# A change to a kernel

A Trainium2 kernel in raw Bass. Each change is traced through the code before it is run; then its result is given, and at the end why.

## The inputs

The reference program's inputs, by name, type and shape:

~~~text
x: float32 [8, 512, 512]
ctx_2048: float32 [8, 64, 512]
mask_BxS2_ik0: int32 [8, 64]
g_xattn: float32 [1]
g_ffn: float32 [1]
L0_xattn_Wq: float32 [512, 512]
L0_xattn_bq: float32 [512]
L0_xattn_Wk: float32 [512, 512]
L0_xattn_bk: float32 [512]
L0_xattn_Wv: float32 [512, 512]
L0_xattn_bv: float32 [512]
L0_xattn_Wo: float32 [512, 512]
L0_xattn_bo: float32 [512]
L0_xattn_ln_gamma: float32 [512]
L0_xattn_ln_beta: float32 [512]
L0_xattn_residual_scale: float32 []
L0_ffn_gate_w: float32 [2048, 512]
L0_ffn_gate_b: float32 [2048]
L0_ffn_val_w: float32 [2048, 512]
L0_ffn_val_b: float32 [2048]
L0_ffn_out_w: float32 [512, 2048]
L0_ffn_out_b: float32 [512]
~~~

## The kernel

This version passes the check below. Parts that the changes do not touch are left out, as marked.

~~~python
import math
from contextlib import ExitStack
import concourse.bass as bass
from concourse import mybir
F32 = mybir.dt.float32
F16 = mybir.dt.float16
BF16 = mybir.dt.bfloat16
I32 = mybir.dt.int32
ALU = mybir.AluOpType
ACT = mybir.ActivationFunctionType
AX = mybir.AxisListType.X
P = 128
# ... lines 13 to 24 left out
GROUP_OF_PART = (0, 2, 3)
# ... lines 26 to 35 stand in the diff
    T = ctx_in.shape[1]
    F = gate_w.shape[0]
    NH = 16
    HD = D // NH
    KC = D // P
    FC = F // P
    NT = S // P
    CW = 512
    NCH = F // CW
    HPC = P // HD
    NPAIR = NH // 2
# ... lines 47 to 50 left out
    with es:
        es.enter_context(nc.allow_non_contiguous_dma(reason="small tables"))
        def sb(name, shape, dt=F32):
# ... lines 54 to 61 stand in the diff
        ternary = sb("ternary", [P, 3 * KC * F], F16)
# ... lines 63 to 77 left out
        def room(n, k=1):
            return arena[:, n * KC * D:(n + k) * KC * D]
        gs = room(0, 2).rearrange("p (t f) -> p t f", t=2)
        probs = room(4, 2).rearrange("p (j s) -> p j s", j=NPAIR)
        q_parts = room(6).bitcast(F16).rearrange("p (j s) -> p j s", j=NPAIR)
        def high_low(n):
            both = room(n).bitcast(F16).rearrange("p (two k s) -> p two k s", two=2, k=KC)
# ... lines 85 to 94 stand in the diff
        hid16 = room(2)[:, 2 * D:].bitcast(F16)
        y_part = room(3)[:, 0:2 * D].rearrange("p (t d) -> p t d", t=2)
# ... lines 97 to 120 left out
        outb_b = sb("outb_b", [P, D])
        kcur = sb("kcur", [P, 2 * NPAIR, 2 * T], F16)
        vcur = sb("vcur", [P, NPAIR, 2 * HD + 2])
# ... lines 124 to 130 stand in the diff
        ones = sb("ones", [P, P])
# ... lines 132 to 167 left out
        xscale = sb("xscale", [P, NT])
# ... lines 169 to 176 left out
        psG, psV, psA = bank[0:2], bank[2:4], bank[4:6]
        psT, psO = bank[6], bank[7]
# ... lines 179 to 182 left out
        def low(ap):
            return ap.bitcast(F16).rearrange("p (n two) -> p n two", two=2)[:, :, 0]
# ... lines 185 to 212 left out
        s_met_sp, s_met_dve, s_met_pool = (sem(f"{e}_waits_met") for e in ("sync", "vector", "pool"))
        s_amax1 = sem("largest_of_partitions")
        s_amax = sem("largest_of_all")
        s_vmax = sem("largest_values")
        s_up = sem("scale_to_float16_ready")
        xa_loaded = [per_row(f"xa{i}_loaded", 16 * NT // 2) for i in range(2)]
# ... lines 219 to 224 left out
        ve1 = per_row("ln1_var_eps", NT)
# ... lines 226 to 234 stand in the diff
        ql_ready = per_row("query_low_ready", KC)
        sc_done = per_row("scores_product", NPAIR)
        p_ready = per_row("exp_ready", NPAIR)
        p_clip = per_row("exp_bounded", NPAIR // 2)
# ... lines 239 to 247 stand in the diff
        ln_ag = per_row("ln23_mean_var", 2 * NT)
# ... lines 249 to 261 left out
        res_ready = per_row("resid_ready", NT)
# ... lines 263 to 278 left out
        iT_ready = per_row("inverse_rows_ready", NT)
        y_ready = per_row("y_ready", NT)
        y_stored = [per_row(f"y_stored{t}", 16) for t in range(NT)]
        def wait(eng, signal, row, n):
            value = signal.count(row, n)
            if isinstance(value, int) and value <= 0:
                return
            eng.wait_ge(signal.sem, value)
        def wait_alone(eng, met, signal, row, n):
            wait(eng, signal, row, n)
            eng.sem_inc(met, 1)
# ... lines 290 to 295 left out
        def ahead(row, t, n):
            return row + (t + n) // NT, (t + n) % NT
# ... lines 298 to 311 left out
        def _(sp):
# ... lines 313 to 316 left out
            def load_w(n, c):
                w = (gate_w, val_w, out_w)[n]
                per = w.shape[0] // P // W_CHUNKS
                sp.dma_start(raw_w[n][c].rearrange("p (r n) -> p r n", r=per),
# ... lines 321 to 327 stand in the diff
                for i in range(HPC):
# ... lines 329 to 333 left out
            def residual_x(row, t):
                last, u = ahead(row, t, -2)
                wait_alone(sp, s_met_sp, x1_ready, last, u + 1)
                sp.dma_start(xres[:, t % 2, :], x[row, t * P:(t + 1) * P, :]).then_inc(xt_loaded[t % 2].sem, 16)
            def hidden_T(row, t):
                last, u = ahead(row, t, -2)
                wait_alone(sp, s_met_sp, o_done, last, u + 1)
                for h in range(2):
# ... lines 342 to 352 stand in the diff
                        if b is FIRST and t == 3:
                            sp.wait_ge(s_bo, 1)
                        residual_x(a, t - 2)
                    if t == 0 and att:
                        if b is not FIRST:
                            load_keys(a)
                        wait_alone(sp, s_met_sp, pv_done, a - 1, NT)
# ... lines 360 to 367 left out
                    if b is FIRST and t == 3:
                        sp.wait_ge(s_wabs, 3 * W_CHUNKS - 1)
                        sp.dma_start(valb_b[:, :], bcast(val_b, F)).then_inc(s_vbias, 16)
                        sp.wait_ge(s_wtr, 2 * W_GROUPS)
# ... lines 372 to 379 stand in the diff
            sp.dma_start(blocks(ctx_raw), ctx_in.rearrange("b t d -> (b t) d")
                         .rearrange("(r p) n -> p r n", p=P)).then_inc(s_ctx, 16)
            for dst, src, s in ((wk_raw, Wk, s_wk), (wv_raw, Wv, s_wv), (wq_raw, Wq, s_wq), (wo_raw, Wo, s_wo)):
                if s is s_wv:
                    for t in range(2):
                        sp.dma_start(xa[:, t, :], x[0, t * P:(t + 1) * P, :]).then_inc(xa_loaded[t].sem, 16)
# ... lines 386 to 400 left out
            for i in GROUP_OF_PART:
# ... lines 402 to 408 stand in the diff
            sp.wait_ge(s_pe, N_ACT)
            load_w(1, 1)
            load_w(1, 2)
# ... lines 412 to 418 stand in the diff
                             bias_dram[i:i + 1, :].to_broadcast([PARTS, F])).then_inc(s_brow, 16)
# ... lines 420 to 434 left out
        def _(pool):
# ... lines 436 to 449 left out
            G.memset(vcur[:], 0.0).then_inc(s_zero, 1)
            pool.wait_ge(s_zero, 1)
            for e in range(2):
                G.memset(vcur[e * T:(e + 1) * T, :, 2 * HD + e:2 * HD + e + 1], 1.0).then_inc(s_zero, 1)
# ... lines 454 to 458 left out
            def root(row, t, k):
                wait(pool, ln_ve, row, 2 * t + k + 1)
                G.tensor_tensor(rstd[:, 1 + k, t:t + 1], var_e[:, 1 + k, t:t + 1], minus_half[:],
                                ALU.pow).then_inc(ln_rs.sem, 1)
            def update_start(row, t):
# ... lines 464 to 471 stand in the diff
                whole, left = inv[:, 0:1], inv[:, 1:2]
                G.tensor_scalar(whole, inv_deq[:], xr[:, t:t + 1], None, ALU.mult).then_inc(iv_ready.sem, 1)
                wait(pool, iv_ready, row, t + 1)
                for j in range(PARTS):
                    src = left if j else whole
                    G.tensor_tensor(inv_cols[:, t % 2, j:PARTS * PARTS:PARTS], ones_p[:],
                                    src.to_broadcast([P, PARTS]), ALU.mult).then_inc(iv_part.sem, 1)
                    if j < PARTS - 1:
# ... lines 480 to 485 stand in the diff
                G.tensor_tensor(resid[:, t, :], x1, outb_b[:], ALU.add).then_inc(res_ready.sem, 1)
# ... lines 487 to 492 stand in the diff
                    wait(pool, p_ready, a - 1, NPAIR)
                    G.tensor_copy(scur[:, 0:1], att_scale[:, bass.ds(a, 1)])
                    G.tensor_copy(scur[:, 1:2], att_bias[:, bass.ds(a, 1)]).then_inc(mask_set.sem, 1)
                for t in range(NT):
                    update = att if t == NT - 1 else ffn
                    if update:
                        update_start(*ahead(b, t, 1))
                    if pre and (b is not FIRST or t):
# ... lines 501 to 508 stand in the diff
                                       bass.bass_isa.ReduceOp.max).then_inc(s_amax, 1)
            def bias_to_parts():
                pool.wait_ge(s_bias, 16)
                for i in range(PARTS):
                    if i:
                        pool.wait_ge(s_bleft, i)
                    G.tensor_copy(bias_cut[:, i, :], bias_left[:]).then_inc(s_bpart, 1)
                    if i < PARTS - 1:
                        pool.wait_ge(s_bpart, i + 1)
                        G.tensor_tensor(bias_left[:], bias_left[:], bias_cut[:, i, :],
                                        ALU.subtract).then_inc(s_bleft, 1)
# ... lines 520 to 541 left out
        def _(act):
# ... lines 543 to 558 left out
            def norm(row, t):
# ... lines 560 to 569 stand in the diff
                    if ffn and not prev and (t, n) == (1, 0):
                        act.wait_ge(s_wtr, 2 * W_GROUPS + 2)
                    wait(act, g_done, b, NCH * t + n + 1)
                    A.activation(gs[:, t % 2, n * CW:(n + 1) * CW], psG[n % 2], ACT.Silu,
                                 scale=dequant[:, t, 0:1]).then_inc(silu_done.sem, 1)
                def quant(row, t):
                    wait(act, hs_ready, row, t + 1)
                    for h in range(2):
                        cols = slice(h * F // 2, (h + 1) * F // 2)
# ... lines 579 to 588 stand in the diff
                    A.copy(inv_rows[:, t % 2, :], psT[:, 2 * P:3 * P]).then_inc(iT_ready.sem, 1)
                def result(row, t):
# ... lines 591 to 593 left out
                    A.activation(y_part[:, t % 2, :], psO, ACT.Identity,
                                 scale=oscale[:, t:t + 1]).then_inc(ys_ready.sem, 1)
                def hidden_codes(row, t, h):
                    cols = slice(h * F // 2, (h + 1) * F // 2)
                    if h == 0:
                        last, u = ahead(row, t, -1)
                        wait(act, hidT_loaded, last, 16 * 2 * (u + 1))
# ... lines 601 to 605 left out
                def query(m):
                    wait(act, q_done, a, m + 1)
                    if b is FIRST and m == 0:
                        act.wait_ge(s_vmax, 1)
# ... lines 610 to 616 stand in the diff
                    A.activation(whole, psA[(m + 1) % 2][:], ACT.Identity, scale=down_q[:, 0:1],
                                 bias=bq_c[:, m:m + 1]).then_inc(qT_ready.sem, 1)
                    wait(act, qT_ready, a, m + 1)
                    A.copy(q_parts[0:P // 2, 2 * m, :], whole[0:P // 2, :])
                    A.copy(q_parts[P // 2:, 2 * m + 1, :], whole[P // 2:, :]).then_inc(qh_ready.sem, 1)
                def exps(js):
                    for j in js:
                        wait(act, sc_done, a, j + 1)
# ... lines 625 to 635 stand in the diff
                    attend = att and t == 2
                    update = att if t == NT - 1 else ffn
                    for n in range(NCH):
                        if n == NCH - 1 and t == 0 and update:
                            round_input(*ahead(b, t, 1))
# ... lines 641 to 647 stand in the diff
                            query(n)
                        if b is FIRST and t == 0 and n == 1:
# ... lines 650 to 670 left out
                    if att and t == 1:
# ... lines 672 to 676 left out
                        if b is FIRST:
                            norm(c, t)
# ... lines 679 to 685 stand in the diff
                        weight_copy(1, W_GROUPS - 1)
                    if update:
# ... lines 688 to 707 left out
            def copies(first, dst):
                for k in range(KC):
                    act.wait_ge(s_pe, first + k + 1)
                    A.copy(dst[:, k, :], bank[(first + k) % SETUP_BANKS]).then_inc(s_free_act, 1)
            def highs(n, hi):
                act.wait_ge(s_up, n + 1)
                for k in range(KC):
                    i = N_ACT + n * KC + k
                    act.wait_ge(s_pe, i + 1)
                    A.activation(hi[:, k, :], bank[i % SETUP_BANKS], ACT.Identity,
                                 scale=up[:, n:n + 1]).then_inc(s_hi, 1)
            for n, dst in enumerate((wkT, wvT, ctxT_all)):
                copies(n * KC, dst)
# ... lines 721 to 738 stand in the diff
            act.wait_ge(s_up, 4)
            A.activation(k_cut[:, 0, :], kT_all, ACT.Identity, scale=up[:, 3:4]).then_inc(s_khi, 1)
# ... lines 741 to 744 left out
        def _(dve):
            V = nc.vector
            step = [0]
            def then(ins):
                step[0] += 1
                ins.then_inc(s_step, 1)
# ... lines 751 to 806 left out
            def q_low(row, m):
                wait(dve, qh_ready, row, m + 1)
                one, other = slice(0, P // 2), slice(P // 2, P)
                whole = q_whole[:, m % 2, :]
# ... lines 811 to 821 stand in the diff
                    part = gs[:, t % 2, n * CW:(n + 1) * CW]
# ... lines 823 to 848 left out
                def statistics(update, pre, row, t, tx):
                    n = 2 * t + 1
                    if update:
                        wait(dve, wo_done, row, t + 1)
                        V.bn_stats(stats[:, t, 1, :], psA[0]).then_inc(ln_stat.sem, 1)
# ... lines 854 to 864 left out
# ... lines 865 to 878 stand in the diff
                    n = 2 * t + 2
                    wait(dve, x1_ready, row, t + 1)
                    V.bn_stats(stats[:, t, 2, :], x1).then_inc(ln_stat.sem, 1)
# ... lines 882 to 885 left out
                def input_scale(row, t):
                    last, u = ahead(row, t, -1)
                    wait(dve, xq_ready, last, u + 1)
                    V.tensor_scalar(x1c, x1, mv[:, t, 2, 0:1], None, ALU.subtract).then_inc(xc_ready.sem, 1)
# ... lines 890 to 902 left out
                def bound(i):
                    wait(dve, p_ready, a, 2 * i + 2)
                    both = probs[:, 2 * i:2 * i + 2, :]
                    V.tensor_scalar(both, both, EXP_HI, EXP_LO, ALU.min, ALU.max).then_inc(p_clip.sem, 1)
                def attention_out(t):
                    sums = psPV_first if b is FIRST and t % 2 else psPV
                    wait(dve, pv_done, a, t + 1)
# ... lines 910 to 926 stand in the diff
                    update = att if t == NT - 1 else ffn
                    down = prev if t == 0 else ffn
# ... lines 929 to 935 left out
                    for n in range(NCH):
# ... lines 937 to 962 left out
                        if n == 0:
                            if update:
                                new_x(*nxt)
                            if pre and not early:
# ... lines 967 to 974 stand in the diff
                            if update and not (att and t == 2):
# ... lines 976 to 994 left out
                    if b is FIRST and t == 0:
# ... lines 996 to 1003 stand in the diff
# ... lines 1004 to 1006 left out
                    if out_w_now and t == 0:
# ... lines 1008 to 1015 stand in the diff
                        for i in range(NPAIR // 2):
# ... lines 1017 to 1053 left out
            def lows(n, hi, lo):
                for k in range(KC):
                    i = n * KC + k
                    dve.wait_ge(s_hi, i + 1)
                    V.scalar_tensor_tensor(out=lo[:, k, :], in0=bank[(N_ACT + i) % SETUP_BANKS],
                                           scalar=up[:, n:n + 1], in1=hi[:, k, :], op0=ALU.mult,
                                           op1=ALU.subtract).then_inc(s_free_dve, 1)
# ... lines 1061 to 1065 left out
            largest(1, s_wo, wo_raw)
# ... lines 1067 to 1075 stand in the diff
            dve.wait_ge(s_tanh, 1)
# ... lines 1077 to 1086 left out
            V.tensor_scalar(amax1[:, 2:3], bq_max[:], 1.0 / D, amax1[:, 0:1], ALU.mult, ALU.max).then_inc(s_amax1, 1)
            for t in range(2, NT):
                x_shift(0, t)
            for i in range(0, N_KV, 2):
                src = kv_raw[:, (i // 2 + 1) % 2, :]
                for e in range(2):
# ... lines 1093 to 1096 left out
                    if i < KC:
                        ins = V.tensor_scalar(part, ps, bk_c[:, m:m + 1], None, ALU.add)
                    else:
# ... lines 1100 to 1108 stand in the diff
                    then(V.tensor_scalar(down_s[:], amax[:, 2:3], amax[:, 3:4], 2.0 * D, ALU.mult, ALU.mult))
# ... lines 1110 to 1144 left out
        def _(pe):
# ... lines 1146 to 1149 left out
            def weight_transpose(n, g):
# ... lines 1151 to 1160 left out
                for i in range(8):
                    if n < 2:
                        k, r = g // 2, 8 * (g % 2) + i
                        per = FC // W_CHUNKS
                        src = low(raw_w[n][r // per])[:, (r % per) * D + k * P:(r % per) * D + (k + 1) * P]
                    else:
                        k, r = 8 * (g % 2) + i, g // 2
# ... lines 1168 to 1180 stand in the diff
                def gate_val(t, i):
                    n = NCH * t + i + 1
                    cols = slice(i * CW, (i + 1) * CW)
                    if i == 0:
                        wait(pe, xqT_ready, b, t + 1)
                        wait(pe, iT_ready, b, t + 1)
                        if t == 0 and not prev:
                            pe.wait_ge(s_brow, 16 * PARTS)
                    for ps, w, done, used in ((psG[i % 2], wg, g_done, silu_done),
# ... lines 1190 to 1192 left out
                        for k in range(KC):
                            ins = M.matmul(ps[:], xqT[:, t % 2, k, :], w[:, k, cols], start=(k == 0),
                                           stop=(w is wv and k == KC - 1))
                        if w is wg:
                            ins = M.matmul(ps[:], inv_rows[:, t % 2, :], bias_parts[:, cols],
                                           start=False, stop=True)
# ... lines 1199 to 1205 stand in the diff
                    M.matmul(psT[:, 2 * P:3 * P], inv_cols[:, t % 2, :], eye_b16[:],
                             start=True, stop=True).then_inc(xq_tr.sem, 1)
                def down(row, t, chunks):
                    if 0 in chunks:
                        last, u = ahead(row, t, -1)
                        wait(pe, ys_ready, last, u + 1)
                        wait(pe, hidT_loaded, row, 16 * 2 * (t + 1))
                    for k in chunks:
                        ins = M.matmul(psO[:], hidT[t % 2][:, k, :], wo2[:, k, :], start=(k == 0), stop=(k == FC - 1))
                    if FC - 1 in chunks:
                        ins.then_inc(o_done.sem, 1)
                def products(ps, pairs):
                    for n, (lhsT, rhs) in enumerate(pairs):
                        if b is FIRST and rhs is bo:
                            pe.wait_ge(s_bo, 1)
# ... lines 1221 to 1228 stand in the diff
                        wait(pe, qT_ready, a, m - 1)
                    cols = slice(m * P, (m + 1) * P)
                    products(psA[(m + 1) % 2], [(w[:, k, cols], h[:, k, :]) for k in range(KC)
                                                for w, h in ((wq_hi, hT_hi), (wq_hi, hT_lo), (wq_lo, hT_hi))]
                             ).then_inc(q_done.sem, 1)
                def scores(j):
# ... lines 1235 to 1242 stand in the diff
                        wait(pe, p_ready, a, j - 1)
                    M.matmul(psA[(j + 1) % 2][:], kcur[:, j, :], q_parts[:, j, :], start=True, stop=False)
                    M.matmul(psA[(j + 1) % 2][:], kcur[:, NPAIR + j, :], q_parts[:, j, :],
                             start=False, stop=True).then_inc(sc_done.sem, 1)
# ... lines 1247 to 1254 stand in the diff
                        wait(pe, c_ready, a, t)
                    elif t == 1:
                        pe.wait_ge(s_wcopy, W_GROUPS)
                    else:
                        wait(pe, c_ready, a, t - 1)
                    sums = psPV_first if b is FIRST and t % 2 else psPV
                    for j in range(NPAIR):
                        for e in range(2):
                            half_rows = slice(e * T, (e + 1) * T)
                            ins = M.matmul(sums[half_rows, j, 0:2 * HD + 2],
# ... lines 1265 to 1284 stand in the diff
                             + [(ones_b16[:], bo)]).then_inc(wo_done.sem, 1)
                out_w_now = ffn and not prev
                for t in range(NT):
                    nxt, last = ahead(b, t, 1), ahead(b, t, -1)
                    update = att if t == NT - 1 else ffn
                    finish = prev if t == 0 else ffn
                    attend = att and t == 2
                    if ffn and t == NT - 1:
                        gate_val(t, 0)
                    if update:
                        if t == 1 and att:
                            wait(pe, qT_ready, a, KC)
                        if t == 3:
                            wait(pe, c_ready, a, NT)
# ... lines 1299 to 1303 left out
                    for i in range(NCH):
                        if ffn and (t < NT - 1 or i):
                            gate_val(t, i)
                        if attend:
# ... lines 1308 to 1315 stand in the diff
                            query(i)
                        if out_w_now and t == 0 and i == NCH - 1:
                            weight_transpose(2, 0)
                        if b is FIRST and t == 0:
                            if i == 2:
                                pe.wait_ge(s_free_dve, N_QO + N_KV)
                            for g in ((), (), (0, 1), range(2, W_GROUPS))[i]:
# ... lines 1323 to 1329 stand in the diff
                                weight_transpose(2, g)
                    if att and t == 1:
                        if out_w_now:
                            pe.wait_ge(s_wcopy, 3 * W_GROUPS)
                        for j in range(NPAIR):
                            scores(j)
                            if finish and j in BETWEEN_SCORES:
                                down(*last, BETWEEN_SCORES[j])
                    if finish and not (att and t == 1):
# ... lines 1339 to 1355 stand in the diff
                    if att and t == 1 and ffn:
                        wait(pe, p_ready, a, NPAIR)
# ... lines 1358 to 1365 stand in the diff
                n = n_pe[0]
# ... lines 1367 to 1383 left out
            def projected(lhsT, rhs):
                def write(ps):
                    for k in range(KC):
                        ins = M.matmul(ps[:], lhsT(k), rhs(k), start=(k == 0), stop=(k == KC - 1))
                    return ins
                return write
            transposes(wk_raw, s_wk, 16)
# ... lines 1391 to 1404 stand in the diff
                    weight_total(0)
# ... lines 1406 to 1408 left out
FIRST = -1
W_CHUNKS = 4
# ... lines 1411 to 1432 left out
~~~

## The check

Each version is built for the chip and then run in the instruction-level simulator with its race detector on. The run must end, and the outputs must be finite and agree with the reference within bounds. A version can fail by a data race, a semaphore race, a deadlock, NaN or inf, wrong values, a read of memory that it has not written, or a refusal by the build. The simulator fills memory that was never written with NaN and refuses most reads of bytes that still belong to an earlier tile.

## Change 1, to the kernel above

~~~diff
--- before.py
+++ after.py
@@ -26,10 +26,10 @@
 EXP_HI, EXP_LO = math.exp(CLIP), math.exp(-CLIP)
 ROUND = 12582912.0 + 0x6600
 class Signal:
-    def __init__(self, sem, per):
-        self.sem, self.per = sem, per
+    def __init__(self, sem, per, first=0):
+        self.sem, self.per, self.first = sem, per, first
     def count(self, row, n):
-        return row * self.per + n
+        return (row - self.first) * self.per + n
 def build(nc, x, ctx_in, mask, g_x, g_f, Wq, bq, Wk, bk, Wv, bv, Wo, bo, ln_g, ln_b, res_scale,
           gate_w, gate_b, val_w, val_b, out_w, out_b, out):
     B, S, D = x.shape
@@ -54,8 +54,8 @@
             return es.enter_context(nc.sbuf_tensor(name, shape, dt))
         def sem(name):
             return es.enter_context(nc.semaphore(name))
-        def per_row(name, per):
-            return Signal(sem(name), per)
+        def per_row(name, per, first=0):
+            return Signal(sem(name), per, first)
         k_dram = nc.dram_tensor("k_scratch", [P, 2 * KC, B, T], F16, kind="Internal").ap()
         bias_dram = nc.dram_tensor("bias_scratch", [PARTS, F], BF16, kind="Internal").ap()
         v_dram = nc.dram_tensor("v_scratch", [BT, D], F32, kind="Internal").ap()
@@ -85,10 +85,11 @@
             return both[:, 0], both[:, 1]
         cT_hi, cT_lo = high_low(7)
         hT_hi, hT_lo = high_low(8)
+        cT_both, hT_both = (room(n).bitcast(F16).rearrange("p (k s) -> p k s", k=2 * KC) for n in (7, 8))
         resid = room(9).rearrange("p (t d) -> p t d", t=NT)
         xa = room(10)[:, 0:2 * D].rearrange("p (t d) -> p t d", t=2)
         xres = room(10)[:, 2 * D:].rearrange("p (t d) -> p t d", t=2)
-        xq32 = room(11)[:, 0:2 * D].rearrange("p (t d) -> p t d", t=2)
+        xq32 = room(11)[:, 0:D]
         c_tok = room(11)[:, 2 * D:].rearrange("p (t d) -> p t d", t=2)
         q_whole = c_tok
         hidT = [r.bitcast(F16).rearrange("p (k n) -> p k n", k=FC) for r in (room(2)[:, 0:2 * D], room(3)[:, 2 * D:])]
@@ -124,7 +125,8 @@
         den_inv = sb("den_inv", [P, NT, NH])
         delta = sb("delta", [P, D])
         x1_both = sb("x1_both", [P, 2 * D])
-        x1, x1c = x1_both[:, 0:D], x1_both[:, D:]
+        x1, x1c = delta[:], x1_both[:, D:]
+        both16 = [r.bitcast(F16) for r in (room(11)[:, D:2 * D], x1_both[:, 0:D])]
         xqT = sb("xqT", [P, 2, KC, P], F16)
         eye = sb("eye", [P, P])
         eye16 = sb("eye16", [P, P], F16)
@@ -226,9 +228,10 @@
         rs1 = per_row("ln1_rstd", NT)
         sh1 = per_row("ln1_shift", NT)
         h_ready = per_row("ln1_out", NT)
-        h_tr = per_row("h_transposed", NT)
-        hi_ready = per_row("hT_high_ready", NT)
-        lo_ready = per_row("hT_low_ready", NT)
+        s_h0_tr, s_h0_hi, s_h0_lo = sem("first_h_transposed"), sem("first_hT_high_ready"), sem("first_hT_low_ready")
+        hi_ready = per_row("h_high_ready", NT, 1)
+        lo_ready = per_row("h_low_ready", NT, 1)
+        hT_loaded = per_row("hT_loaded", 16 * NT, 1)
         q_done = per_row("q_product", KC)
         qT_ready = per_row("qT_ready", KC)
         qh_ready = per_row("query_high_ready", KC)
@@ -239,9 +242,9 @@
         pv_done = per_row("pv_product", NT)
         den_ready = per_row("denominators_inverse", NT)
         c_ready = per_row("attention_output", NT)
-        c_tr = per_row("attention_output_transposed", NT)
-        ch_ready = per_row("cT_high_ready", NT)
-        cl_ready = per_row("cT_low_ready", NT)
+        ch_ready = per_row("attention_output_high_ready", NT)
+        cl_ready = per_row("attention_output_low_ready", NT)
+        cT_loaded = [per_row(f"cT{i}_loaded", 16 * NT // 2) for i in range(2)]
         wo_done = per_row("wo_product", NT)
         d_ready = per_row("delta_ready", NT)
         ln_stat = per_row("ln23_stats", 2 * NT)
@@ -321,7 +324,7 @@
                              rows_of(w, c, per)).then_inc(s_wt[n][c], 16)
             def normed_x(row, t):
                 last, u = ahead(row, t, -2)
-                wait_alone(sp, s_met_sp, h_tr, last, u + 1)
+                wait_alone(sp, s_met_sp, lo_ready, last, u + 1)
                 sp.dma_start(xa[:, t % 2, :], x[row, t * P:(t + 1) * P, :]).then_inc(xa_loaded[t % 2].sem, 16)
             def load_keys(row):
                 wait_alone(sp, s_met_sp, sc_done, row - 1, NPAIR)
@@ -342,11 +345,22 @@
                     wait_alone(sp, s_met_sp, h16_ready, row, 2 * t + h + 1)
                     sp.dma_start_transpose(hidT[t % 2][:, h * FC // 2:(h + 1) * FC // 2, :],
                                            hid16[:, h * F // 2:(h + 1) * F // 2]).then_inc(hidT_loaded.sem, 16)
+            def h_T(row, t):
+                if t == 0:
+                    wait_alone(sp, s_met_sp, q_done, row - 1, KC)
+                wait_alone(sp, s_met_sp, lo_ready, row, t + 1)
+                sp.dma_start_transpose(hT_both[:, :, t * P:(t + 1) * P], both16[0]).then_inc(hT_loaded.sem, 16)
+            def c_T(row, t):
+                if t == 0:
+                    wait_alone(sp, s_met_sp, wo_done, row - 1, NT)
+                wait_alone(sp, s_met_sp, cl_ready, row, t + 1)
+                sp.dma_start_transpose(cT_both[:, :, t * P:(t + 1) * P], both16[t % 2]).then_inc(cT_loaded[t % 2].sem, 16)
             def body(b, prev, ffn, att, pre):
                 a, c = b + 1, b + 2
                 for t in range(NT):
-                    if pre and (b is not FIRST or t >= 2):
-                        normed_x(c, t)
+                    if pre and b is not FIRST and t == 0:
+                        for u in range(2):
+                            normed_x(c, u)
                     if t < 2 and ffn:
                         residual_x(b, t + 2)
                     if t >= 2 and att:
@@ -372,8 +386,17 @@
                         load_w(2, W_CHUNKS - 1)
                     if prev if t == 0 else ffn:
                         hidden_T(*ahead(b, t, -1))
+                    if pre and t in (1, 2):
+                        normed_x(c, t + 1)
                     if prev if t < 2 else ffn:
                         store(*ahead(b, t, -2))
+                    if att and t == 2:
+                        for u in range(NT):
+                            c_T(a, u)
+                    if pre and t == 3:
+                        h_T(c, 2)
+                    if pre and t != 2:
+                        h_T(c, t)
             def store(b, t):
                 wait_alone(sp, s_met_sp, y_ready, b, t + 1)
                 sp.dma_start(out[b, t * P:(t + 1) * P, :], resid[:, t, :]).then_inc(y_stored[t].sem, 16)
@@ -402,7 +425,8 @@
                 sp.dma_start(bo_left[GROUP * i:GROUP * i + 1, :],
                              bo.rearrange("(a n) -> a n", a=1)).then_inc(s_bol, 16)
             for t in range(2, NT):
-                normed_x(0, t)
+                sp.wait_ge(s_h0_tr, t - 1)
+                sp.dma_start(xa[:, t % 2, :], x[0, t * P:(t + 1) * P, :]).then_inc(xa_loaded[t % 2].sem, 16)
             for c in range(W_CHUNKS):
                 load_w(0, c)
             load_w(1, 0)
@@ -412,7 +436,8 @@
             sp.wait_ge(s_bpart, PARTS)
             sp.dma_start(bias_dram.rearrange("j (p c) -> p j c", p=P), bias_cut[:, :, :]).then_inc(s_bst, 16)
             for t in range(2):
-                normed_x(1, t)
+                sp.wait_ge(s_h0_tr, t + 3)
+                sp.dma_start(xa[:, t, :], x[1, t * P:(t + 1) * P, :]).then_inc(xa_loaded[t].sem, 16)
             sp.wait_ge(s_bst, 16)
             for i in range(PARTS):
                 sp.dma_start(bias_parts[PARTS * i:PARTS * (i + 1), :],
@@ -464,8 +489,7 @@
                 wait(pool, xt_loaded[t % 2], row, 16 * (t // 2 + 1))
                 G.tensor_tensor(xres[:, t % 2, :], xres[:, t % 2, :], beta_b[:], ALU.add).then_inc(xres_ready.sem, 1)
                 root(row, t, 0)
-            def update_rest(row, t):
-                root(row, t, 1)
+            def update_inverse(row, t):
                 last, u = ahead(row, t, -2)
                 wait_alone(pool, s_met_pool, xq_tr, last, u + 1)
                 wait_alone(pool, s_met_pool, xr_ready, row, t + 1)
@@ -480,6 +504,7 @@
                         wait(pool, iv_part, row, PARTS * t + j + 1)
                         G.tensor_tensor(left, src, inv_cols[:, t % 2, j:j + 1], ALU.subtract).then_inc(iv_left.sem, 1)
                         wait(pool, iv_left, row, (PARTS - 1) * t + j + 1)
+            def update_resid(row, t):
                 wait(pool, y_stored[t], row - 1, 16)
                 if row is FIRST + 1 and t == 0:
                     pool.wait_ge(s_wtr, 2 * W_GROUPS)
@@ -487,6 +512,14 @@
             def result(row, t):
                 wait(pool, ys_ready, row, t + 1)
                 G.tensor_tensor(resid[:, t, :], resid[:, t, :], y_part[:, t % 2, :], ALU.add).then_inc(y_ready.sem, 1)
+            def h_low(row, t):
+                wait(pool, hi_ready, row, t + 1)
+                G.tensor_tensor(both16[0][:, D:], xa[:, t % 2, :], both16[0][:, 0:D],
+                                ALU.subtract).then_inc(lo_ready.sem, 1)
+            def c_low(row, t):
+                wait(pool, ch_ready, row, t + 1)
+                G.tensor_tensor(both16[t % 2][:, D:], c_tok[:, t % 2, :], both16[t % 2][:, 0:D],
+                                ALU.subtract).then_inc(cl_ready.sem, 1)
             def body(b, prev, ffn, att, pre):
                 a, c = b + 1, b + 2
                 if att:
@@ -501,8 +534,25 @@
                         ln1_root(c, t)
                     if prev if t < 2 else ffn:
                         result(*ahead(b, t, -2))
+                    attend = att and t == 2
+                    if attend:
+                        c_low(a, 0)
+                    if pre and t == 3:
+                        h_low(c, 2)
                     if update:
-                        update_rest(*ahead(b, t, 1))
+                        root(*ahead(b, t, 1), 1)
+                    if attend:
+                        c_low(a, 1)
+                    if update:
+                        update_inverse(*ahead(b, t, 1))
+                    if attend:
+                        c_low(a, 2)
+                    if update:
+                        update_resid(*ahead(b, t, 1))
+                    if attend:
+                        c_low(a, 3)
+                    if pre and t != 2:
+                        h_low(c, t)
             def largest_of_all(n):
                 pool.wait_ge(s_amax1, n + 1)
                 G.partition_all_reduce(amax[:, n:n + 1], amax1[:, n:n + 1], P,
@@ -560,10 +610,20 @@
                 wait(act, sh1, row, t + 1)
                 A.activation(xa[:, t % 2, :], xa[:, t % 2, :], ACT.Identity, scale=rstd[:, 0, t:t + 1],
                              bias=shift1[:, t:t + 1]).then_inc(h_ready.sem, 1)
+            def first_h_high(t):
+                act.wait_ge(s_h0_tr, t + 1)
+                A.copy(hT_hi[:, :, t * P:(t + 1) * P],
+                       psA[1].rearrange("p (k n) -> p k n", k=KC)).then_inc(s_h0_hi, 1)
             def h_high(row, t):
-                wait(act, h_tr, row, t + 1)
-                A.copy(hT_hi[:, :, t * P:(t + 1) * P],
-                       psA[1].rearrange("p (k n) -> p k n", k=KC)).then_inc(hi_ready.sem, 1)
+                if t == 2:
+                    wait(act, cT_loaded[0], row - 1, 16 * (NT // 2))
+                else:
+                    last, u = ahead(row, t, -1)
+                    wait(act, hT_loaded, last, 16 * (u + 1))
+                if row is FIRST + 2 and t == 0:
+                    act.wait_ge(s_vmax, KC // 2)
+                wait(act, h_ready, row, t + 1)
+                A.copy(both16[0][:, 0:D], xa[:, t % 2, :]).then_inc(hi_ready.sem, 1)
             def body(b, prev, ffn, att, pre):
                 a, c = b + 1, b + 2
                 def silu(t, n):
@@ -579,10 +639,10 @@
                         A.activation(gs[:, t % 2, cols], gs[:, t % 2, cols], ACT.Identity,
                                      scale=hscale[:, t:t + 1], bias=round_c[:, 0:1]).then_inc(hq_ready.sem, 1)
                 def round_input(row, t):
-                    last, u = ahead(row, t, -2)
+                    last, u = ahead(row, t, -1)
                     wait(act, xq_tr, last, u + 1)
                     wait(act, xs_ready, row, t + 1)
-                    A.activation(xq32[:, t % 2, :], x1c, ACT.Identity, scale=xscale[:, t:t + 1],
+                    A.activation(xq32, x1c, ACT.Identity, scale=xscale[:, t:t + 1],
                                  bias=round_c[:, 0:1]).then_inc(xq_ready.sem, 1)
                 def inverse_rows(row, t):
                     wait(act, xqT_ready, row, t + 1)
@@ -610,7 +670,7 @@
                     if ffn and not prev and m == 0:
                         act.wait_ge(s_wabs, 3 * W_CHUNKS)
                     if m < 2:
-                        wait(act, c_tr, b, NT)
+                        wait(act, cl_ready, b, NT)
                     else:
                         wait(act, ql_ready, a, m - 1)
                     whole = q_whole[:, m % 2, :]
@@ -625,11 +685,12 @@
                         A.activation(probs[:, j, :], psA[(j + 1) % 2][:], ACT.Exp, scale=scur[:, 0:1],
                                      bias=scur[:, 1:2]).then_inc(p_ready.sem, 1)
                 def c_high(t):
-                    wait(act, c_tr, a, t + 1)
-                    if t == 0:
-                        wait(act, wo_done, b, NT)
-                    A.copy(cT_hi[:, :, t * P:(t + 1) * P],
-                           psT.rearrange("p (k n) -> p k n", k=KC)).then_inc(ch_ready.sem, 1)
+                    last, u = ahead(a, t, -2)
+                    wait(act, cT_loaded[t % 2], last, 16 * (u // 2 + 1))
+                    if t == 0 and pre:
+                        wait(act, hT_loaded, c, 16 * 2)
+                    wait(act, c_ready, a, t + 1)
+                    A.copy(both16[t % 2][:, 0:D], c_tok[:, t % 2, :]).then_inc(ch_ready.sem, 1)
                 for t in range(NT):
                     last = ahead(b, t, -1)
                     down = prev if t == 0 else ffn
@@ -641,7 +702,10 @@
                         if ffn:
                             silu(t, n)
                         if ffn and not prev and (t, n) == (0, 0):
+                            wait(act, cl_ready, b, NT)
                             sum_abs(2, W_CHUNKS - 1)
+                        if pre and (t, n) == (3, 0):
+                            h_high(c, 2)
                         if n == NCH - 1 and t > 1 and update:
                             round_input(*ahead(b, t, 1))
                         if att and t == 0:
@@ -679,7 +743,7 @@
                         exps(range(NPAIR - 2, NPAIR))
                     if update and t == 1 and not att:
                         round_input(*ahead(b, t, 1))
-                    if pre:
+                    if pre and t != 2:
                         h_high(c, t)
                     if b is FIRST and t == 3:
                         weight_copy(1, W_GROUPS - 2)
@@ -721,18 +785,18 @@
             for t in range(2):
                 norm(0, t)
             highs(0, wq_hi)
-            h_high(0, 0)
+            first_h_high(0)
             highs(1, wo_hi)
-            h_high(0, 1)
+            first_h_high(1)
             act.wait_ge(s_tab, 16 * N_TABLES)
             A.activation(tanh_x[:], gates[:, 0:1], ACT.Tanh)
             A.activation(tanh_f[:], gates[:, 1:2], ACT.Tanh).then_inc(s_tanh, 1)
             for t in range(2, NT):
                 norm(0, t)
-            h_high(0, 2)
+            first_h_high(2)
             sum_abs(0, 0)
             sum_abs(0, 1)
-            h_high(0, 3)
+            first_h_high(3)
             sum_abs(0, 2)
             sum_abs(0, 3)
             round_w(0, 0)
@@ -811,11 +875,11 @@
                 V.tensor_tensor(q_parts[other, 2 * m, :], whole[one, :], q_parts[one, 2 * m, :], ALU.subtract)
                 V.tensor_tensor(q_parts[one, 2 * m + 1, :], whole[other, :], q_parts[other, 2 * m + 1, :],
                                 ALU.subtract).then_inc(ql_ready.sem, 1)
-            def h_low(row, t):
-                wait(dve, hi_ready, row, t + 1)
+            def first_h_low(t):
+                dve.wait_ge(s_h0_hi, t + 1)
                 V.tensor_tensor(hT_lo[:, :, t * P:(t + 1) * P],
                                 psA[1].rearrange("p (k n) -> p k n", k=KC),
-                                hT_hi[:, :, t * P:(t + 1) * P], ALU.subtract).then_inc(lo_ready.sem, 1)
+                                hT_hi[:, :, t * P:(t + 1) * P], ALU.subtract).then_inc(s_h0_lo, 1)
             def body(b, prev, ffn, att, pre):
                 a, c = b + 1, b + 2
                 def hidden(t, n):
@@ -865,14 +929,14 @@
                     if pre:
                         x_stats_var(c, tx)
                     if update:
+                        last, u = ahead(row, t, -1)
+                        wait(dve, res_ready, last, u + 1)
                         V.scalar_tensor_tensor(out=delta[:], in0=psA[0], scalar=mv[:, t, 1, 0:1], in1=gamma_b[:],
                                                op0=ALU.subtract, op1=ALU.mult).then_inc(d_ready.sem, 1)
                 def new_x(row, t):
                     wait(dve, d_ready, row, t + 1)
                     wait(dve, ln_rs, row, 2 * t + 1)
                     wait(dve, xres_ready, row, t + 1)
-                    last, u = ahead(row, t, -1)
-                    wait(dve, res_ready, last, u + 1)
                     V.scalar_tensor_tensor(out=x1, in0=delta[:], scalar=rstd[:, 1, t:t + 1], in1=xres[:, t % 2, :],
                                            op0=ALU.mult, op1=ALU.add).then_inc(x1_ready.sem, 1)
                 def x1_stats(row, t):
@@ -910,17 +974,12 @@
                     V.reciprocal(den_inv[:, t, :].rearrange("p (j e) -> p j e", e=2),
                                  sums[:, :, 2 * HD:2 * HD + 2]).then_inc(den_ready.sem, 1)
                     last, u = ahead(a, t, -2)
-                    wait(dve, c_tr, last, u + 1)
+                    wait(dve, cl_ready, last, u + 1)
                     wait(dve, den_ready, a, t + 1)
                     V.tensor_tensor(c_tok[:, t % 2, :].rearrange("p (j e d) -> p j e d", e=2, d=HD),
                                     sums[:, :, 0:2 * HD].rearrange("p j (e d) -> p j e d", e=2),
                                     den_inv[:, t, :].rearrange("p (j e a) -> p j e a", e=2, a=1)
                                     .to_broadcast([P, NPAIR, 2, HD]), ALU.mult).then_inc(c_ready.sem, 1)
-                def c_low(t):
-                    wait(dve, ch_ready, a, t + 1)
-                    cols = slice(t * P, (t + 1) * P)
-                    V.tensor_tensor(cT_lo[:, :, cols], psT.rearrange("p (k n) -> p k n", k=KC), cT_hi[:, :, cols],
-                                    ALU.subtract).then_inc(cl_ready.sem, 1)
                 out_w_now = ffn and not prev
                 for t in range(NT):
                     nxt, last = ahead(b, t, 1), ahead(b, t, -1)
@@ -967,8 +1026,6 @@
                                 x_shift(c, t)
                             if out_w_now and t == 0:
                                 weight_sum(2)
-                        if att and t == 2 and n:
-                            c_low(n - 1)
                         if n == 1:
                             if update:
                                 x1_stats(*nxt)
@@ -996,8 +1053,6 @@
                         q_low(a, KC - 1)
                     if update and att and t < 2:
                         xq_T(*nxt)
-                    if pre:
-                        h_low(c, t)
                     if b is FIRST and t == 0:
                         values_up()
                         dve.wait_ge(s_wcopy, W_GROUPS // 2)
@@ -1008,8 +1063,6 @@
                         weight_copy(2, 1)
                     if att and t == 0 and b is not FIRST:
                         q_low(a, KC - 1)
-                    if att and t == 2:
-                        c_low(NT - 1)
                     if b is FIRST and t == 1:
                         weight_sum(1)
                     if att and t == 1 and b is not FIRST:
@@ -1067,9 +1120,9 @@
             scale_up(0)
             scale_up(1)
             lows(0, wq_hi, wq_lo)
-            h_low(0, 0)
+            first_h_low(0)
             lows(1, wo_hi, wo_lo)
-            h_low(0, 1)
+            first_h_low(1)
             for t in range(2, NT):
                 x_stats(0, t)
             dve.wait_ge(s_tab, 16 * N_TABLES)
@@ -1100,9 +1153,9 @@
                         ins = V.tensor_tensor(part, ps, delta[:], ALU.add)
                     ins.then_inc(s_free_dve, 1)
                 if i == 0:
-                    h_low(0, 2)
+                    first_h_low(2)
                 if i == KC - 2:
-                    h_low(0, 3)
+                    first_h_low(3)
                     weight_sum(0)
                 if i == KC:
                     scale_up(3)
@@ -1168,13 +1221,13 @@
                         src = low(raw_w[n][r])[:, k * P:(k + 1) * P]
                     ins = M.transpose(half(ps)[:, i * P:(i + 1) * P], src, eye16[:])
                 ins.then_inc(s_wtr, 1)
-            def h_transpose(row, t):
+            def first_h_transpose(t):
                 if t:
-                    wait(pe, lo_ready, row, t)
-                wait(pe, h_ready, row, t + 1)
+                    pe.wait_ge(s_h0_lo, t)
+                wait(pe, h_ready, 0, t + 1)
                 for k in range(KC):
                     ins = M.transpose(psA[1][:, k * P:(k + 1) * P], xa[:, t % 2, k * P:(k + 1) * P], eye[:])
-                ins.then_inc(h_tr.sem, 1)
+                ins.then_inc(s_h0_tr, 1)
             bo = bo_parts[:]
             def body(b, prev, ffn, att, pre):
                 a, c = b + 1, b + 2
@@ -1199,7 +1252,7 @@
                         ins.then_inc(done.sem, 1)
                 def xq_transpose(row, t):
                     wait(pe, xq_ready, row, t + 1)
-                    codes = low(xq32[:, t % 2, :])
+                    codes = low(xq32)
                     for k in range(KC):
                         M.transpose(half(psT)[:, k * P:(k + 1) * P], codes[:, k * P:(k + 1) * P], eye16[:])
                     wait(pe, iv_part, row, PARTS * (t + 1))
@@ -1221,8 +1274,10 @@
                         ins = M.matmul(ps[:], lhsT, rhs, start=(n == 0), stop=(n == len(pairs) - 1))
                     return ins
                 def query(m):
-                    if m == 0:
-                        wait(pe, lo_ready, a, NT)
+                    if m == 0 and b is FIRST:
+                        pe.wait_ge(s_h0_lo, NT)
+                    elif m == 0:
+                        wait(pe, hT_loaded, a, 16 * NT)
                     if m == 1:
                         wait(pe, d_ready, b, 2)
                     if m >= 2:
@@ -1235,8 +1290,7 @@
                     if j == 0:
                         wait(pe, ql_ready, a, KC)
                         wait(pe, k_loaded, a, 16 * 2 * HPC)
-                        if pre:
-                            wait(pe, lo_ready, c, 1)
+                        wait(pe, qT_ready, a, KC)
                     if j == 1:
                         wait(pe, d_ready, b, 3)
                     if j >= 2:
@@ -1247,8 +1301,6 @@
                 def weighted(t):
                     if t == 0:
                         wait(pe, d_ready, b, NT)
-                        if pre:
-                            wait(pe, lo_ready, c, 2)
                         wait(pe, v_loaded, a, 16 * 2)
                         wait(pe, p_clip, a, NPAIR // 2)
                     elif b is not FIRST:
@@ -1265,20 +1317,8 @@
                                            probs[:, j, t * P + e * T:t * P + (e + 1) * T], vcur[:, j, :],
                                            start=True, stop=True)
                     ins.then_inc(pv_done.sem, 1)
-                def c_transpose(t):
-                    wait(pe, c_ready, a, t + 1)
-                    if t:
-                        wait(pe, cl_ready, a, t)
-                    else:
-                        wait(pe, iT_ready, b, NT - 1)
-                    if t == NT - 1 and ffn:
-                        wait(pe, iT_ready, b, NT)
-                    for k in range(KC):
-                        ins = M.transpose(psT[:, k * P:(k + 1) * P], c_tok[:, t % 2, k * P:(k + 1) * P], eye[:])
-                    ins.then_inc(c_tr.sem, 1)
                 def project(row, t):
-                    if t == 0:
-                        wait(pe, cl_ready, row, NT)
+                    wait(pe, cT_loaded[t % 2], row, 16 * (t // 2 + 1))
                     rows_t = slice(t * P, (t + 1) * P)
                     products(psA[0], [(o[:, k, rows_t], w[:, k, :]) for k in range(KC)
                                       for o, w in ((cT_hi, wo_hi), (cT_hi, wo_lo), (cT_lo, wo_hi))]
@@ -1308,8 +1348,6 @@
                             weighted(i)
                             if b is FIRST and i == 1:
                                 weight_total(1)
-                            if i:
-                                c_transpose(i - 1)
                         if out_w_now and t == 0 and i == 1:
                             weight_total(2)
                         if att and t == 0:
@@ -1323,7 +1361,7 @@
                                 weight_transpose(0, g)
                         if out_w_now and t == 1:
                             if i == 0:
-                                wait(pe, lo_ready, c, 1)
+                                wait(pe, qT_ready, a, KC)
                                 wait(pe, d_ready, b, 3)
                                 pe.wait_ge(s_wcopy, 2 * W_GROUPS + OUT_W_EARLY)
                             for g in ((2, 3), (4, 5), (6, 7), ())[i]:
@@ -1339,17 +1377,7 @@
                         down(*last, range(FC // 2))
                     if update and att and t == 1:
                         xq_transpose(*nxt)
-                    if pre:
-                        if att and t == 0:
-                            wait(pe, qT_ready, a, KC - 1)
-                        if att and t == 1:
-                            wait(pe, p_ready, a, NPAIR - 1)
-                        if attend:
-                            wait(pe, c_ready, a, NT)
-                        h_transpose(c, t)
                     if update and not (att and t == 1):
-                        if attend:
-                            wait(pe, cl_ready, a, NT - 1)
                         xq_transpose(*nxt)
                     if out_w_now and t == 0:
                         weight_transpose(2, 1)
@@ -1358,8 +1386,6 @@
                         project(*ahead(b, t, 2))
                     if finish:
                         down(*last, range(AFTER_SCORES if att and t == 1 else FC // 2, FC))
-                    if attend:
-                        c_transpose(NT - 1)
             pe.wait_ge(s_eye, 3)
             n_pe = [0]
             def product(write):
@@ -1391,14 +1417,14 @@
             transposes(wv_raw, s_wv, 16)
             transposes(ctx_clean, s_ctxc, 1)
             transposes(wq_raw, s_wq, 16)
-            h_transpose(0, 0)
+            first_h_transpose(0)
             transposes(wo_raw, s_wo, 16)
-            h_transpose(0, 1)
+            first_h_transpose(1)
             pe.wait_ge(s_free_act, N_ACT)
             for m in range(KC):
                 product(projected(lambda k: wkT[:, k, m * P:(m + 1) * P], lambda k: ctxT_all[:, k, :]))
                 if m % 2:
-                    h_transpose(0, 2 + m // 2)
+                    first_h_transpose(2 + m // 2)
             for r in range(KC):
                 product(projected(lambda k: ctxT_all[:, k, r * P:(r + 1) * P], lambda k: wvT[:, k, :]))
                 if r == 0:
~~~

### Trace

1. Hunks in order.
   - `Signal` gains `first`; count becomes `(row - first) * per + n`.
   - `cT_both`/`hT_both` view rooms 7 and 8 as [P, 8, 512] F16. `xq32` shrinks to one slot, `room(11)[:, 0:D]`.
   - `x1` moves onto `delta`. `both16` covers `room(11)[:, D:2D]` and `x1_both[:, 0:D]`.
   - Semaphores: `s_h0_*` for row 0; `hi_ready`, `lo_ready`, `hT_loaded` based at row 1; `cT_loaded[2]`; `h_tr` and `c_tr` go.
   - SP: `normed_x` waits on `lo_ready`; new `h_T`, `c_T`; loads reordered; setup waits on `s_h0_tr`.
   - Pool: `update_rest` is split; new `h_low`, `c_low`.
   - ACT: `first_h_high`; `h_high` and `c_high` become SBUF copies; `round_input` waits one tile back.
   - DVE: `first_h_low`; the `res_ready` wait moves to `statistics`; `c_low` goes.
   - PE: `h_transpose` (after row 0) and `c_transpose` go, and waits are replaced.

2. Shapes. A room is KC*D = 2048 fp32 columns, 4096 F16 = 8*512. `both16[i]` is [128, 1024] F16: high in 0:512, low in 512:1024. Transposing gives 8 blocks of [128,128]. Blocks 0..3 land in k 0..3 (hi) and 4..7 in lo, which matches "(two k s)". The dtype is 2-byte, the destination is SBUF, the issuer is SP, and column starts are multiples of 256 bytes. The new destination has a stride of 512 elements between blocks, where `hidT` is dense; the Trainium skill's listed constraints do not exclude that.

3. Do two transpose streams meet? The skill's DMA page says transposes from different streams corrupt each other. `hidden_T`, `h_T` and `c_T` all use `sp.dma_start_transpose`, so there is a single SP stream.

4. `both16[0]` lifetime. For c=1: `h_high(1,0)` waits `hT_loaded` on row 0, count (0-1)*64+64 = 0, so no wait, plus `s_vmax` ≥ 2. `h_high(1,1)` waits 16. `c_high(0)` waits `hT_loaded` 32 when `pre`, and `cT_loaded[0]` for (b,2). `c_high(2)` waits `cT_loaded[0]` 16 of row a. `h_high(c,2)` waits 32 of it. `h_high(c,3)` waits `hT_loaded` 48. `h_high(c+1,0)` waits 64. Pool low halves follow `hi_ready`/`ch_ready`, hence the same waits. Every reuse follows the DMA that read the buffer.

5. Shared completion semaphores. Could DMA 2 help meet a wait meant for DMA 1? `c_T(a,2)` waits `cl_ready` 3, whose chain contains `c_high(2)` having met `cT_loaded[0]` 16, so `c_T(a,0)` has landed. `h_T(c,1)` follows `h_high(c,1)`, which met 16; `h_T(c,2)` follows `c_high(0)`, which met 32; `h_T(c,3)` follows 48. On `hT_loaded` and on each `cT_loaded`, only one transfer is in flight.

6. Is `s_vmax` ≥ KC//2 = 2 reachable? The increments are in left-out lines. Its name, the existing `act.wait_ge(s_vmax, 1)` before the write of `q_whole`, and a `kv_raw` slot index `(i // 2 + 1) % 2` fit two value pairs, i=4 in slot 1 and i=6 in slot 0. That agrees with one increment per pair, but no printed line proves it.

7. `hT` and `cT` overwrite. `h_T(c,0)` waits `q_done` (a, KC), so every query of row a has read hT. `c_T(a,0)` waits `wo_done` (b, NT). Readers: query(0) waits `hT_loaded` 16*NT; `project` waits `cT_loaded[t%2]` at 16, 16, 32, 32.

8. `c_tok`/`q_whole`. `attention_out(t)` waits `cl_ready` two tiles back; `c_low` reads `c_tok` after `ch_ready`, so ACT's read precedes too. `query(m<2)` waits `cl_ready` (b, NT), and `sum_abs(2, ...)` has gained that same wait.

9. `x1` on `delta`. `statistics` writes delta for (b,t+1) after `res_ready` (b,t), which is Pool's last read of x1. Other reads (`bn_stats`, `x1c`) are DVE's own, and `res_ready` covers them too, since Pool waits for `xr_ready` of that tile before `update_resid`. At (0,0) the count is -4+4 = 0. For (a,0) in step 3 it needs `update_resid(b,3)`, which Pool issues in step 2. The producer lies one step earlier.

10. `xq32` with one slot: `round_input` waits `xq_tr` one tile back, and `xq_transpose` increments after reading the codes. PE issued that in the previous step, so no cycle.

11. PSUM with the removed PE waits. `scores(0)` writes psA[1], read for query(2); `qT_ready` (a, KC) covers that. `weighted(0)` keeps `d_ready` and `p_clip`; `p_clip` implies every exp has read psA. The next body's query(0) on psA[1] follows PE's step-3 `wait(pe, c_ready, a, NT)`. On psT, `gate_val(t,0)` waits `xqT_ready` and `iT_ready` before the next `xq_transpose`, and no c tiles remain there.

12. Does xa reuse hold? `normed_x(c,2)` waits `lo_ready` (c,0), the last reader, after ACT's `hi_ready`. Row 1 tiles 0 and 1 wait `s_h0_tr` 3 and 4; row 0's later readers use psA[1], not xa.

13. Deadlock, step 2. Pool: `c_low(a,0)`, root, `c_low(a,1)`, inverse, `c_low(a,2)`, resid, `c_low(a,3)`. `attention_out(2)` needs `c_low(a,0)`, before the root; `attention_out(3)` needs `c_low(a,1)`, after a root fed by `x1_stats` at n=1. SP must pass `hidden_T(b,1)`, `store(b,0)` and `normed_x(c,3)` before `c_T(a,0)`. So ACT must issue `hidden_codes(b,1,·)` before `c_high(2)`. Those call sites are left out; the printed lines show no cycle.

14. Deadlock, step 3. `h_low(c,2)` needs `cT_loaded[0]` 32, from SP's step 2, which needs Pool's step 2. ACT's `h_high(c,3)` needs `h_T(c,2)` at the end of SP's step. In the FIRST body SP first passes `s_wabs` ≥ 11 and `s_wtr` ≥ 16, and ACT's `weight_copy(1, W_GROUPS-2)` comes after `h_high(c,3)`. A cycle needs the sixteenth transpose to wait for that copy; the bank choice lies in left-out lines 1151 to 1160. This is the main open suspicion, not a demonstrated cycle.

15. Step 0: SP ends with `h_T(c,0)`, needing Pool's end of step 0; Pool's `update_resid(b,1)` needs `store(b-1,1)`, issued in the previous body's step 3. `update_start(b,1)` needs `residual_x(b,1)`, also from the previous body. No loop.

16. Values: F16 high and F32-minus-high low reproduce the former split, only before the transpose. Pool reads SBUF alone, so its new subtractions are legal operands.

17. Weighing. Buffer, PSUM and semaphore reuse all close on printed waits. The riskiest new access is the three-way sharing of `both16[0]` by h and c tiles, closed by `wait(act, hT_loaded, c, 16 * 2)` and `wait(act, cT_loaded[0], row - 1, 16 * (NT // 2))`. What could still fail is a hang in the FIRST body's step 3 through hidden lines. A pass is forecast.

Verdict before the run: it passes the check (chance of passing: 66 in 100).

### Result

The version passed the check. It also gave the right result on a Trainium2 chip.

## Why change 1 passed

A near version failed with a semaphore race:

~~~text
SemaphoreRace: Activation (I-1476) waits for semaphore $187 cT_loaded >= 16, which can be met by SP (I-141) (incremented it to 16) and also by SP (I-144) (incremented it to 32): on hardware the wait may pass after either.
~~~

From that version to this one:

~~~diff
--- before.py
+++ after.py
@@ -245,5 +245,5 @@
         ch_ready = per_row("attention_output_high_ready", NT)
         cl_ready = per_row("attention_output_low_ready", NT)
-        cT_loaded = per_row("cT_loaded", 16 * NT)
+        cT_loaded = [per_row(f"cT{i}_loaded", 16 * NT // 2) for i in range(2)]
         wo_done = per_row("wo_product", NT)
         d_ready = per_row("delta_ready", NT)
@@ -355,5 +355,5 @@
                     wait_alone(sp, s_met_sp, wo_done, row - 1, NT)
                 wait_alone(sp, s_met_sp, cl_ready, row, t + 1)
-                sp.dma_start_transpose(cT_both[:, :, t * P:(t + 1) * P], both16[t % 2]).then_inc(cT_loaded.sem, 16)
+                sp.dma_start_transpose(cT_both[:, :, t * P:(t + 1) * P], both16[t % 2]).then_inc(cT_loaded[t % 2].sem, 16)
             def body(b, prev, ffn, att, pre):
                 a, c = b + 1, b + 2
@@ -617,5 +617,5 @@
             def h_high(row, t):
                 if t == 2:
-                    wait(act, cT_loaded, row - 1, 16 * (NT - 1))
+                    wait(act, cT_loaded[0], row - 1, 16 * (NT // 2))
                 else:
                     last, u = ahead(row, t, -1)
@@ -687,5 +687,5 @@
                 def c_high(t):
                     last, u = ahead(a, t, -2)
-                    wait(act, cT_loaded, last, 16 * (u + 1))
+                    wait(act, cT_loaded[t % 2], last, 16 * (u // 2 + 1))
                     if t == 0 and pre:
                         wait(act, hT_loaded, c, 16 * 2)
@@ -1319,5 +1319,5 @@
                     ins.then_inc(pv_done.sem, 1)
                 def project(row, t):
-                    wait(pe, cT_loaded, row, 16 * (t + 1))
+                    wait(pe, cT_loaded[t % 2], row, 16 * (t // 2 + 1))
                     rows_t = slice(t * P, (t + 1) * P)
                     products(psA[0], [(o[:, k, rows_t], w[:, k, :]) for k in range(KC)
~~~

The fragile place is reuse of the two `both16` slots. `c_high(2)` overwrites slot 0, so it must know that `c_T(a, 0)` has finished reading. `c_T(a, 1)` waits only for `cl_ready` 2; `c_high(1)` needs slot 1 free from the previous row. Tiles 0 and 1 can therefore be in flight together.

In the near version both incremented one `cT_loaded`. The message has Activation I-1476 waiting for 16, which SP I-141 or SP I-144 could meet. By value these are likely row 0's `c_high(2)`, `c_T(0, 0)` and `c_T(0, 1)`.

The rule stands in the message and in the Trainium skill's DMA page: engines finish independently, so two DMAs in flight on one semaphore can fill each other's count. The page asks for one semaphore per in-flight slot. `then_inc(cT_loaded[t % 2].sem, 16)` does that, and `c_high` waits on `cT_loaded[t % 2]`.

Within a slot the chain is strict: `c_T(a, 2)` needs `cl_ready` 3, hence `ch_ready` 3, hence `c_high(2)` past 16. Tile 3 follows tile 1 likewise through `c_high(3)`. `hT_loaded` can stay single because each `h_high` waits for the preceding h transposes, directly or through `c_high(0)`. What the near version does on a chip is not run.

The trace in hindsight. Step 5 decided it, asking whether a second DMA could help meet a wait and closing that through `cl_ready`, `c_high(2)` and `cT_loaded[0]` 16; it walked the even slot and h, not the odd c slot. Step 6 guessed the increments of `s_vmax` from its name and neighbouring uses. Steps 13 and 14 left deadlock doubts in unprinted ACT call sites and bank choice. The completed run settles that no such hang occurs there, and that `s_vmax` reaches 2. The correct chip run also fits step 3's single SP transpose stream and step 2's strided destination.

To carry over. When a change feeds a two-slot buffer to DMAs, trace whether the second DMA can be issued before the first is known complete; if so, and if some wait counts the first without the second, check that each slot has its own completion semaphore and that each reuse waits on that slot's count.
